# A change to a kernel

A Trainium2 kernel in raw Bass. Each change is traced through the code before it is run; then its result is given, and at the end why.

## The inputs

The reference program's inputs, by name, type and shape:

~~~text
x: float32 [128, 128, 128]
adj: float32 [128, 128]
L0_gnn_Wg0: float32 [128, 128]
L0_gnn_bg0: float32 [128]
L0_gnn_Wg1: float32 [128, 128]
L0_gnn_bg1: float32 [128]
L0_gnn_Wih: float32 [4, 512, 128]
L0_gnn_Whh: float32 [4, 512, 128]
L0_gnn_bih: float32 [4, 512]
L0_gnn_bhh: float32 [4, 512]
L1_gnn_W: float32 [128, 384]
L2_gnn_W1: float32 [256, 128]
L2_gnn_b1: float32 [256]
L2_gnn_g1: float32 [256]
L2_gnn_be1: float32 [256]
L2_gnn_W2: float32 [128, 256]
L2_gnn_b2: float32 [128]
L2_gnn_g2: float32 [128]
L2_gnn_be2: float32 [128]
L3_gnn_W: float32 [3, 128, 128]
L3_gnn_bias: float32 [128]
~~~

## The kernel

This version passes the check below. Parts that the changes do not touch are left out, as marked.

~~~python
from contextlib import ExitStack
import concourse.bass as bass
from concourse import mybir
ALU = mybir.AluOpType
ACT = mybir.ActivationFunctionType
AX = mybir.AxisListType
F32 = mybir.dt.float32
F32R = mybir.dt.float32r
BF16 = mybir.dt.bfloat16
P = 128
EPS = 1e-5
MASKED = -1e30
LANES = 3
LB = 8
LC = LB * P
HALF = LC // 2
GB = 4
GC = GB * P
# ... lines 19 to 21 left out
I, F, G, O = range(4)
# ... lines 23 to 154 left out
def wait_if(eng, sem, value):
    if not (isinstance(value, int) and value <= 0):
        eng.wait_ge(sem, value)
def gnn_stack(nc, x_sbd, adj, adjT, Wg0, bg0, Wg1, bg1, WihT, WhhT, bih, bhh, Wqkv, W1T, b1, g1, be1,
              W2T, b2, g2, be2, W3, bias3, out_tbd):
    B = x_sbd.shape[1]
    UNITS = B // LB
    GROUPS = B // GB
# ... lines 163 to 169 left out
    def units_of(lane):
        return (UNITS - lane + LANES - 1) // LANES
    def cycles(order, do):
        for at, (what, n, unit) in enumerate(order):
            do(at, what, n, unit, unit % LANES, unit // LANES)
    def groups(eng, order, do, pairs=2):
        for head in range(2 * pairs):
            for what, part, late in order:
                if head >= late:
                    do(what, part, head - late, (head - late) % 2)
        with eng.Fori(pairs, GROUPS // 2) as i:
            for head in range(2):
                for what, part, late in order:
                    do(what, part, i * 2 + (head - late), (head - late) % 2)
        for head in range(GROUPS, GROUPS + max(late for _, _, late in order)):
            for what, part, late in order:
                if late > head - GROUPS:
                    do(what, part, head - late, (head - late) % 2)
    def late_groups(eng, order, do):
        def head_of(head, at):
            for what, part, late in order:
                if not isinstance(head, int) or 0 <= head - late < GROUPS:
                    do(what, part, head - late, (at - late) % 4)
        warm = 8
        for head in range(warm):
            head_of(head, head)
        with eng.Fori(warm // 4, GROUPS // 4) as i:
            for at in range(4):
                head_of(i * 4 + at, at)
        for head in range(GROUPS, GROUPS + max(late for _, _, late in order)):
            head_of(head, head)
    ctx = ExitStack()
    with ctx:
        def sb(name, cols, dt=F32):
            return ctx.enter_context(nc.sbuf_tensor(name, [P, cols], dt))
        def sem(name):
            return ctx.enter_context(nc.semaphore(name))
        def lane_sems(name):
            return [sem(f"{name}_{s}") for s in range(LANES)]
# ... lines 209 to 212 left out
        banks = ctx.enter_context(nc.psum_tensor("banks", [P, 8, 512], F32))
        xs_all = sb("x_all", B * P)
        consts = sb("consts", 1024)
        mask = sb("mask", GC, BF16)
        ident_bf = sb("ident_bf", P, BF16)
        HOME = {("aggregate", 0): 7, ("attend", 0): 4, ("attend", 1): 4, ("attend", 2): 4, ("attend", 3): 4,
                ("back", 0): 4, ("first", 0): 6, ("first", 1): 5, ("keys", 0): 6, ("probT", 0): 4, ("probT", 1): 4,
                ("probT", 2): 6, ("probT", 3): 5, ("queries", 0): 7, ("turn", 0): 7, ("values", 0): 5}
        def home(what, part=0):
            return banks[:, HOME[(what, part)], :]
        class Area:
            def __init__(self, whole, at=0):
                self.whole, self.at = whole, at
            def take(self, cols):
                self.at += cols
                assert self.at <= self.whole.shape[1], (self.at, self.whole.shape)
                return self.whole[:, self.at - cols:self.at]
        def pair(pool, cols):
            return (pool.take(cols), pool.take(cols))
        def cut(hl, a, b):
# ... lines 233 to 239 stand in the diff
        bn_cols = c.take(16)
        bn_work = c.take(32)
        small = [c.take(6 * LB + 6 * LB) for _ in range(LANES)]
        maxes = c.take(GB * HEADS)
        shift_cols = c.take(2 * GB)
        hat_work = c.take(8)
        ones_sq = c.take(P)
        wqkv = sb("wqkv", 3 * P)[:, :]
        early = ExitStack()
        r = Area(early.enter_context(nc.sbuf_tensor("early_rounded", [P, LANES * 4 * LC + 2 * (7 * 4 + 1) * P + 4 * P],
                                                    F32R)))
        order = list(range(1, LANES)) + [0]
        mid_h = {lane: (pair(r, LC), pair(r, LC)) for lane in order}
        mid_r = [mid_h[lane][0] for lane in range(LANES)]
        h_r = [mid_h[lane][1] for lane in range(LANES)]
# ... lines 255 to 259 left out
        f = Area(early.enter_context(nc.sbuf_tensor("early_scratch", [P, LANES * 9 * HALF + 2 * P], F32)))
        x_in = [f.take(LC) for _ in range(LANES)]
        h_f = [f.take(LC) for _ in range(LANES)]
        gate_all = [f.take(4 * HALF) for _ in range(LANES)]
        gate_f = [[g[:, j * HALF:(j + 1) * HALF] for j in range(4)] for g in gate_all]
        cell_f = [f.take(HALF) for _ in range(LANES)]
        hs_f = [g[O] for g in gate_f]
        adjT_f, wg1_f = f.take(P), f.take(P)
        h1_f = [g[:, 0:LC] for g in gate_all]
        mid2_f = [g[:, LC:2 * LC] for g in gate_all]
        w = Area(xs_all)
# ... lines 271 to 277 left out
        CHUNK_BEHIND = {event: n for n, event in enumerate((
            ("gcn", 1, 0), ("gcn", 1, 1), ("gcn", 2, 0), ("gcn", 3, 0), ("gcn", 2, 1), ("gcn", 3, 1), ("gates",
            1, 0)))}
        def chunk(n):
            name, (hi, lo), k = CHUNKS[n]
            cols = slice(k * G4, (k + 1) * G4)
            return raw[name][:, cols], hi[:, cols], lo[:, cols]
# ... lines 285 to 295 stand in the diff
        agg_r = [pair(kept_r, GC) for _ in range(2)]
        mid = ExitStack()
        fm = Area(mid.enter_context(nc.sbuf_tensor("attention_scratch", [P, 18 * GC], F32)))
        xg, xT_f = fm.take(GC), fm.take(GC)
        q_f, k_f = fm.take(GC), fm.take(GC)
        prob = [fm.take(2 * HEADS * P) for _ in range(2)]
        probT = [fm.take(HEADS * P) for _ in range(GB)]
        vals = [fm.take(GB * HEADS * DH) for _ in range(2)]
        attT = fm.take(GC)
# ... lines 305 to 314 stand in the diff
        o_f = [f3.take(GC) for _ in range(2)]
        x2_back = [f3.take(GC) for _ in range(2)]
        hid_f = [[y3[u], y4[u]] for u in range(2)]
        late_small = f3.take(2 * 12 * 2 * GB)
        x2_away = nc.dram_tensor("x2_away", [P, B, P], F32, kind="Internal").ap()
        weights_in, lstm_weights_in, lstm_weights_lo = sem("weights_in"), sem("lstm_weights_in"), sem("lstm_weights_lo")
        mask_in, lstm_weights_hi = sem("mask_in"), sem("lstm_weights_hi")
        late_weights_in = sem("late_weights_in")
# ... lines 323 to 346 left out
        def each_batch(ap):
            return ap.unsqueeze(1).broadcast_to([P, LB // 2, P])
        def f32(ap):
            return ap.bitcast(F32)
        def by_batch(ap, n):
            return ap.rearrange("q (b t) -> q b t", b=n)
# ... lines 353 to 378 left out
        def bank(which, n):
            return banks[:, 4 * which + n, :]
# ... lines 381 to 385 left out
        def ln_statistics(dve, y, s, nb, work, base, done, negate=False):
# ... lines 387 to 390 left out
            dve.wait_ge(work, base + 1)
            nc.vector.tensor_tensor(d, st[:, :, 1], st[:, :, 4], ALU.subtract)
            nc.vector.scalar_tensor_tensor(out=m2, in0=st[:, :, 2], scalar=P * EPS, in1=st[:, :, 5],
                                           op0=ALU.add, op1=ALU.add).then_inc(work, 1)
            dve.wait_ge(work, base + 2)
            nc.vector.scalar_tensor_tensor(out=q, in0=d, scalar=0.25, in1=d, op0=ALU.mult, op1=ALU.mult)
            nc.vector.scalar_tensor_tensor(out=mean, in0=d, scalar=-0.5 if negate else 0.5, in1=st[:, :, 4],
                                           op0=ALU.mult, op1=ALU.subtract if negate else ALU.add).then_inc(work, 1)
            dve.wait_ge(work, base + 3)
            nc.vector.scalar_tensor_tensor(out=var, in0=m2, scalar=1.0 / P, in1=q,
                                           op0=ALU.mult, op1=ALU.add).then_inc(done, 1)
        def ln_moments(pool, s, nb, work, base, done):
            st, (d, m2, q, mean, var, half) = ln_cols(s, nb)
            pool.wait_ge(work, base + 1)
            nc.gpsimd.tensor_tensor(d, st[:, :, 1], st[:, :, 4], ALU.subtract)
            nc.gpsimd.tensor_tensor(m2, st[:, :, 2], st[:, :, 5], ALU.add).then_inc(work, 1)
            pool.wait_ge(work, base + 2)
            nc.gpsimd.tensor_tensor(half, d, minus_half[:, 0:nb], ALU.mult)
            nc.gpsimd.tensor_scalar(m2, m2, 1.0 / P, EPS, ALU.mult, ALU.add).then_inc(work, 1)
            pool.wait_ge(work, base + 3)
            nc.gpsimd.tensor_tensor(q, half, half, ALU.mult)
            nc.gpsimd.tensor_tensor(mean, half, st[:, :, 4], ALU.subtract).then_inc(work, 1)
            pool.wait_ge(work, base + 4)
            nc.gpsimd.tensor_tensor(var, m2, q, ALU.add).then_inc(done, 1)
# ... lines 415 to 445 left out
        adjk_made = sem("adjk_made")
        late_hi, late_lo = sem("late_hi"), sem("late_lo")
        agg_sums, agg_hi, agg_lo = sem("agg_sums"), sem("agg_hi"), sem("agg_lo")
        w1_sums, first_kept, bn1_done = half_sems("w1_sums"), half_sems("first_kept"), sem("bn1_done")
        bn_work_done, bn_var, bn_rstd = sem("bn_work_done"), sem("bn_var"), sem("bn_rstd")
        hid_kept = sem("hid_kept")
        w2_sums, z_kept, bn2_done = sem("w2_sums"), sem("z_kept"), sem("bn2_done")
# ... lines 453 to 459 stand in the diff
        def heads_of(ap):
            return ap.rearrange("q (h b j) -> q h b j", h=HEADS, b=GB // 2)
        def xcols(g, n=GC):
            if isinstance(g, int):
                return xs_all[:, g * n:(g + 1) * n]
            return xs_all[:, bass.ds(g * n, n)]
        def first_cols(m, g):
            if m == 0:
                return xcols(g)
# ... lines 469 to 474 stand in the diff
        @block.sync
        def _(sp):
            def load(dst, src, sem=weights_in):
                sp.dma_start(dst, src).then_inc(sem, 16)
            def weights_behind(unit):
                if unit == 2:
                    load(raw["ih"], WihT, lstm_weights_in)
# ... lines 482 to 484 left out
                    for turn in range(HEADS):
                        cols, at = slice(turn * P, (turn + 1) * P), turn * DH
                        load(raw["adj"][0:P - at, cols], adj[at:P, :], mask_in)
                        if turn:
# ... lines 489 to 493 left out
            load(raw["bg0"], bg0.unsqueeze(0).broadcast_to([P, P]))
            load(raw["bg1"], bg1.unsqueeze(0).broadcast_to([P, P]))
            ORDER = order_of(SP_ORDER)
            def do(at_event, what, n, unit, lane, rr):
                if what == "load":
                    wait_if(sp, norm_work[lane], rr * 5 - 3)
                    sp.dma_start(by_batch(x_in[lane], LB), x_sbd[:, batches_of(unit), :])\
                      .then_inc(x_loaded[lane], 16)
                    weights_behind(unit)
            cycles(ORDER, do)
            for lane in range(1, LANES):
# ... lines 505 to 511 stand in the diff
                sp.dma_start(bn_cols[:, 6 + j:7 + j], v.unsqueeze(1)).then_inc(late_weights_in, 16)
            def rows(g):
                return slice(g * GB, g * GB + GB) if isinstance(g, int) else bass.ds(g * GB, GB)
            def put_away(g):
                sp.wait_ge(x2_kept, g + 1)
                sp.dma_start(x2_away[:, rows(g), :], by_batch(x2_f, GB)).then_inc(x2_stored, 16)
            put_away(0)
            with sp.Fori(1, GROUPS) as g:
                put_away(g)
            def fetch(g, u):
                if isinstance(g, int) and g == 0:
                    sp.wait_ge(x2_stored, 16 * GROUPS)
                    sp.wait_ge(bn1_done, 2 * GROUPS)
                wait_if(sp, y3_made, g - 1)
                sp.dma_start(by_batch(x2_back[u], GB), x2_away[:, rows(g), :]).then_inc(x2_loaded[u], 16)
            def put(g, u):
                sp.wait_ge(out_ready, g + 1)
                sp.dma_start(out_tbd[:, rows(g), :], by_batch(o_f[u], GB)).then_inc(out_stored[u], 16)
            for g in range(6):
                fetch(g, g % 2)
            with sp.Fori(0, GROUPS // 2 - 3) as i:
# ... lines 533 to 535 left out
            for g in range(GROUPS - 6, GROUPS):
                put(g, g % 2)
            for u in range(2):
                sp.wait_ge(out_stored[u], 16 * (GROUPS // 2))
        LATE = 5 + 1 + 6
        @block.gpsimd
        def _(pool):
            nc.gpsimd.memset(ident, 0.0).then_inc(ident_zero, 1)
# ... lines 544 to 548 left out
            nc.gpsimd.affine_select(out=ident, in_=ident, compare_op=ALU.not_equal, fill=1.0, base=0,
                                    pattern=[[-1, P]], channel_multiplier=1).then_inc(ident_one, 1)
# ... lines 551 to 555 left out
            def do(at_event, what, n, unit, lane, rr):
# ... lines 557 to 560 left out
                if what == "statistics":
                    pool.wait_ge(variances[lane], rr + 1)
                    ln_rstd(lane, LB).then_inc(rstds[lane], 1)
            cycles(ORDER[:-1], do)
            do_unit = do
            def last_unit():
                cycles(ORDER[-1:], do_unit)
# ... lines 568 to 575 stand in the diff
                        pool.wait_ge(x1_kept[0], 1)
                        for lane in range(LANES):
                            pool.wait_ge(gate_sums[lane], units_of(lane) * NGATE)
                    if isinstance(g, int) and g == 2:
                        for lane in range(LANES):
                            pool.wait_ge(x1_kept[lane], units_of(lane))
                    wait_if(pool, x_turned, g)
# ... lines 583 to 590 left out
                if what == "padd":
                    pool.wait_ge(y_made, g + 1)
                    nc.gpsimd.tensor_tensor(y_f, y_f, xcols(g), ALU.add).then_inc(y_sums, 1)
# ... lines 594 to 604 left out
            def split_late_weights():
                for n, (name, (hi, lo)) in enumerate(splits2):
                    pool.wait_ge(late_hi, n + 1)
                    nc.gpsimd.tensor_tensor(lo, raw2[name], f32(hi), ALU.subtract).then_inc(late_lo, 1)
            groups(pool, [("rstd", 0, 4), ("copy", 0, 0), ("padd", 0, 3)], do, pairs=4)
# ... lines 610 to 615 left out
            def do(what, part, g, place):
                pool.wait_ge(late_var, g + 1)
                wait_if(pool, out_ready, g - 5)
                wait_if(pool, x3_kept, min(g - 1, GROUPS) if isinstance(g, int) else g - 1)
                _, _, _, mean, var, rstd = late_cols(place % 2)
                lo = GB if isinstance(g, int) and g >= GROUPS else 0
                hi = GB if isinstance(g, int) and g < 4 else 2 * GB
                nc.gpsimd.tensor_tensor(rstd[:, lo:hi], var[:, lo:hi], minus_half[:, lo:hi], ALU.pow)\
                  .then_inc(late_rstd, 1)
                pool.wait_ge(late_rstd, g + 1)
                if hi == GB:
                    nc.gpsimd.memset(shift_cols[:, (place % 2) * GB:(place % 2) * GB + GB], 0.0).then_inc(shift4, 1)
# ... lines 628 to 640 stand in the diff
                return nc.scalar.activation(dst, src, ACT.Copy)
            act.wait_ge(weights_in, 16 * NCONV)
            for name, (hi, _) in splits:
                copy(hi, raw[name]).then_inc(weights_hi, 1)
            act.wait_ge(rows_zero, 1)
            for row in (0, 32, 64):
                copy(bias0_rows[row:row + 1, :], raw["bg0"][row:row + 1, :]).then_inc(rows_hi, 1)
# ... lines 648 to 650 left out
            def weights_high(n):
                act.wait_ge(lstm_weights_in, 16 * NLSTM)
                whole, hi, _ = chunk(n)
                copy(hi, whole).then_inc(lstm_weights_hi, 1)
            ORDER = order_of(ACT_ORDER)
            def do(at_event, what, n, unit, lane, rr):
                if what == "gcn":
                    for half in range(2):
# ... lines 659 to 661 left out
                        sums = bank(bank_set(what, n, unit), (0, 2, 0, 2)[n] + half)
                        if n == 0:
                            copy(mid_r[lane][0][:, cols], sums).then_inc(gcn_hi[lane], 1)
                        elif n == 1:
                            nc.scalar.activation(h1_f[lane][:, cols], sums, ACT.Relu).then_inc(gcn_hi[lane], 1)
                        elif n == 2:
                            copy(mid2_f[lane][:, cols], sums).then_inc(gcn_hi[lane], 1)
                        else:
                            nc.scalar.activation(time_major(h_r[lane][0][:, cols]), turned(sums), ACT.Relu)\
                              .then_inc(gcn_hi[lane], 1)
                if what == "gates":
# ... lines 673 to 678 left out
                    for j, gate in enumerate(step[4]):
                        act.wait_ge(gate_sums[lane], rr * NGATE + gate_at[n] + j + 1)
                        at = (step[0] - 1) * 4 + gate
                        nc.scalar.activation(gate_f[lane][gate][:, 0:cols],
                                             bank(bank_set("lstm", n, unit), gate)[:, 0:cols],
                                             ACT.Tanh if gate == G else ACT.Sigmoid,
                                             bias=lstm_bias[:, at:at + 1]).then_inc(gates_open[lane], 1)
# ... lines 686 to 690 left out
            def with_weights(at_event, what, n, unit, lane, rr):
                do(at_event, what, n, unit, lane, rr)
# ... lines 693 to 695 left out
            def do(what, part, g, place):
                if what == "turned":
# ... lines 698 to 701 left out
                    copy(xT_f, home("turn")).then_inc(xT_kept, 1)
                    if isinstance(g, int) and g == 3:
                        act.wait_ge(late_weights_in, 16 * LATE)
                        for name, (hi, _) in splits2:
                            copy(hi, raw2[name]).then_inc(late_hi, 1)
# ... lines 707 to 714 left out
                if what == "values":
# ... lines 716 to 718 left out
                    copy(vals[place], home("values")).then_inc(v_kept, 1)
# ... lines 720 to 731 left out
                if what == "norm":
# ... lines 733 to 736 left out
                    for b in range(GB):
                        ins = nc.scalar.activation(x2_f[:, b * P:(b + 1) * P], y_f[:, b * P:(b + 1) * P], ACT.Identity,
                                                   bias=shift_cols[:, b:b + 1], scale=rstd[:, b:b + 1])
                    ins.then_inc(x2_kept, 1)
                if what == "aggregated":
# ... lines 742 to 744 left out
                    copy(agg_r[place][0], home("aggregate")).then_inc(agg_hi, 1)
                if what == "first":
                    act.wait_ge(w1_sums[part], g + 1)
                    copy(first_cols(part, g), home("first", part)).then_inc(first_kept[part], 1)
            groups(act, [("keys", 0, 1), ("exp", 0, 2), ("queries", 0, 1), ("exp", 1, 2), ("probT", 0, 2),
                          ("values", 0, 1), ("first", 0, 5), ("turned", 0, 0), ("probT", 1, 2), ("probT", 3, 2),
                          ("probT", 2, 2), ("aggregated", 0, 4), ("att", 0, 2), ("first", 1, 5), ("norm", 0, 3)], do, pairs=4)
            act.wait_ge(bn_work_done, 6)
            def hidden(i, u):
                g = i * 2 + u
                wait_if(act, w2_sums, g - 1)
                for m in range(2):
                    nc.scalar.activation(hid_f[u][m], first_cols(m, g), ACT.Relu, bias=bn_work[:, 14 + m:15 + m],
# ... lines 758 to 760 left out
            with act.Fori(1, GROUPS // 2) as i:
# ... lines 762 to 764 left out
            def do(what, part, g, place):
                if what == "scaled":
                    wait_if(act, z_turned, g)
                    nc.scalar.activation(z_f, xcols(g), ACT.Identity, bias=bn_work[:, 14:15],
                                         scale=bn_work[:, 10:11]).then_inc(z_scaled, 1)
                if what == "mixed":
                    act.wait_ge(mixed, g * GB + part + 1)
# ... lines 772 to 781 stand in the diff
                    _, _, _, _, _, rstd = late_cols(place % 2)
                    for b in range(GB):
                        at = (place % 2) * GB + b
                        ins = nc.scalar.activation(o_f[place % 2][:, b * P:(b + 1) * P],
# ... lines 786 to 793 stand in the diff
                dve.wait_ge(rows_zero, 2)
                for row in (0, 32):
                    nc.vector.memset(f32(ones_rows[row:row + 1, :]), 1.0).then_inc(rows_made, 1)
                dve.wait_ge(rows_hi, 5)
                for row, rows, whole in ((64, bias0_rows, raw["bg0"]), (32, bias1_rows, raw["bg1"]),
                                         (32, rowsum_rows, bank(0, 3)[:, 0:P])):
                    nc.vector.tensor_tensor(rows[row:row + 1, :], whole[row:row + 1, :], f32(rows[row:row + 1, :]),
                                            ALU.subtract).then_inc(rows_made, 1)
            def gate_bias():
                dve.wait_ge(lstm_weights_in, 16 * NLSTM)
                nc.vector.tensor_tensor(lstm_bias, bias_parts[:, 0:4 * SKIPS], bias_parts[:, 4 * SKIPS:8 * SKIPS],
                                        ALU.add).then_inc(consts_made, 1)
            def mask_parts():
                dve.wait_ge(mask_in, 16 * 8)
                dve.wait_ge(ident_one, 1)
                nc.vector.tensor_copy(ident_bf[:, :], ident)
                nc.vector.tensor_scalar(mask[:, :], raw["adj"], 0.0, MASKED, ALU.is_equal, ALU.mult)
            def weights_low(n):
                dve.wait_ge(lstm_weights_hi, n + 1)
                whole, hi, lo = chunk(n)
                nc.vector.tensor_tensor(lo, whole, f32(hi), ALU.subtract).then_inc(lstm_weights_lo, 1)
            bias_rows()
            ORDER = order_of(DVE_ORDER)
            def do(at_event, what, n, unit, lane, rr):
                if what == "gcn" and n in (0, 3):
                    for half in range(2):
# ... lines 820 to 822 left out
                        sums = bank(bank_set(what, n, unit), (0, 2, 0, 2)[n] + half)
                        if n == 0:
                            nc.vector.tensor_tensor(mid_r[lane][1][:, cols], sums, f32(mid_r[lane][0][:, cols]),
                                                    ALU.subtract).then_inc(gcn_lo[lane], 1)
                        else:
                            nc.vector.scalar_tensor_tensor(out=time_major(h_r[lane][1][:, cols]),
                                                           in0=turned(sums), scalar=0.0,
                                                           in1=f32(time_major(h_r[lane][0][:, cols])), op0=ALU.max,
                                                           op1=ALU.subtract).then_inc(gcn_lo[lane], 1)
                if what == "cell":
# ... lines 833 to 841 left out
                    else:
# ... lines 843 to 847 left out
                        nc.vector.tensor_tensor(cell, cell, gi, ALU.add).then_inc(cells[lane], 1)
# ... lines 849 to 863 left out
                if what == "residual":
                    for half in range(2):
                        cols = slice(half * HALF, (half + 1) * HALF)
                        dve.wait_ge(h_turned[lane], rr * 2 + half + 1)
                        nc.vector.tensor_tensor(h_f[lane][:, cols], x_in[lane][:, cols],
                                                bank(bank_set(what, n, unit), half), ALU.add)\
# ... lines 870 to 873 left out
                if what == "norm":
                    dve.wait_ge(rstds[lane], rr + 1)
                    ln_apply(xcols(unit, LC), h_f[lane], lane, LB).then_inc(x1_kept[lane], 1)
            def with_weights(at_event, what, n, unit, lane, rr):
                do(at_event, what, n, unit, lane, rr)
# ... lines 879 to 886 left out
            def hat_sums():
                dve.wait_ge(late_weights_in, 16 * LATE)
                dve.wait_ge(adjk_made, 3)
                nc.vector.tensor_tensor(nadj, nadj, ident, ALU.add)
                nc.vector.tensor_tensor(nadjT, nadjT, ident, ALU.add).then_inc(hat_work_done, 1)
                dve.wait_ge(hat_work_done, 1)
                nc.vector.tensor_reduce(out=hat_work[:, 0:1], in_=nadj, axis=AX.X, op=ALU.add)
                nc.vector.tensor_reduce(out=hat_work[:, 1:2], in_=nadjT, axis=AX.X, op=ALU.add)
                nc.vector.tensor_tensor(diag, nadj, ident, ALU.mult).then_inc(hat_work_done, 1)
                dve.wait_ge(hat_work_done, 2)
                nc.vector.tensor_reduce(out=hat_work[:, 2:3], in_=diag, axis=AX.X, op=ALU.add)
                nc.vector.tensor_tensor(hat_work[:, 3:4], hat_work[:, 0:1], hat_work[:, 1:2], ALU.add)\
# ... lines 899 to 902 left out
            def hat_scaled():
                dve.wait_ge(hat_pow, 1)
                nc.vector.tensor_scalar(diag, ident, hat_work[:, 5:6], None, ALU.mult).then_inc(hat_work_done, 1)
                nc.vector.tensor_scalar(nadjT, nadjT, hat_work[:, 5:6], None, ALU.mult).then_inc(hat_work_done, 1)
            def hat_made():
                dve.wait_ge(hat_work_done, 6)
                dve.wait_ge(hat_product, 1)
                nc.vector.tensor_tensor(raw2["hatT"], nadjT, home("aggregate")[:, 0:P], ALU.mult).then_inc(hat_turned, 1)
            def do(what, part, g, place):
                n = GB // 2 * HEADS
                score = banks[:, 0:HEADS, part * 2 * P:(part + 1) * 2 * P].rearrange("q h (b j) -> q h b j", b=GB // 2)
# ... lines 914 to 917 left out
                if what == "sub":
# ... lines 919 to 921 left out
                    nc.vector.tensor_tensor(heads_of(prob[part]), score,
                                            largest.unsqueeze(3).broadcast_to([P, HEADS, GB // 2, P]),
# ... lines 924 to 928 left out
                if what == "sum":
                    dve.wait_ge(exps[part], g + 1)
                    nc.vector.tensor_reduce(out=sums[place][:, part * n:(part + 1) * n].rearrange("q (b h) -> q h b", h=HEADS),
                                            in_=heads_of(prob[part]), axis=AX.X, op=ALU.add).then_inc(summed[part], 1)
                if what == "recip":
# ... lines 934 to 936 left out
                    nc.vector.reciprocal(rden, sums[place]).then_inc(inverted, 1)
                if what == "add":
# ... lines 939 to 941 left out
                    parts = [ap.rearrange("q (n d) -> q n d", d=DH) for ap in (y_f, home("back"))]
                    nc.vector.tensor_tensor(parts[0], parts[1], rden.unsqueeze(2).broadcast_to([P, GB * HEADS, DH]),
                                            ALU.mult).then_inc(y_made, 1)
                if what == "stats":
                    if isinstance(g, int) and g == 0:
                        for lane in range(LANES):
# ... lines 948 to 951 left out
                if what == "agg_low":
# ... lines 953 to 955 left out
                    nc.vector.tensor_tensor(agg_r[place][1], home("aggregate"), f32(agg_r[place][0]), ALU.subtract)\
                      .then_inc(agg_lo, 1)
                if what == "stats_of":
                    dve.wait_ge(first_kept[part], g + 1)
                    at = part * GROUPS * 6 + g * 6
                    dst = bn1_stats[:, at:at + 6] if isinstance(at, int) else bn1_stats[:, bass.ds(at, 6)]
                    nc.vector.bn_stats(dst, first_cols(part, g)).then_inc(bn1_done, 1)
            groups(dve, [("add", 0, 2), ("stats_of", 0, 5), ("stats_of", 1, 5), ("sum", 0, 1), ("stats", 0, 2),
                          ("sum", 1, 1), ("max", 0, 0), ("max", 1, 0), ("agg_low", 0, 3), ("recip", 0, 1),
                          ("sub", 0, 0), ("sub", 1, 0)], do, pairs=4)
            bn1_v = bn1_stats.rearrange("q (m g k) -> q m g k", m=2, k=6)
            dve.wait_ge(bn1_done, 2 * GROUPS)
# ... lines 968 to 972 left out
            nc.vector.tensor_tensor(bn_work[:, 4:6], mv[:, :, 0], bn_cols[:, 0:2], ALU.add).then_inc(bn_work_done, 1)
            nc.vector.tensor_scalar(bn_work[:, 6:8], mv[:, :, 1], EPS, None, ALU.add).then_inc(bn_var, 1)
# ... lines 975 to 984 left out
            nc.vector.tensor_tensor(bn_work[:, 14:16], bn_work[:, 16:18], bn_cols[:, 4:6], ALU.add)\
              .then_inc(bn_work_done, 1)
            def second_sums(i, u):
# ... lines 988 to 991 left out
                nc.vector.bn_stats(dst, banks[:, 4 + u, :]).then_inc(bn2_done, 1)
                nc.vector.tensor_copy(xcols(g), banks[:, 4 + u, :]).then_inc(z_kept, 1)
            with dve.Fori(0, GROUPS // 2) as i:
                for u in range(2):
                    second_sums(i, u)
            dve.wait_ge(bn2_done, GROUPS)
            nc.vector.bn_aggr(bn_work[:, 0:2], bn2_stats).then_inc(bn_work_done, 1)
            dve.wait_ge(bn_work_done, 7)
            nc.vector.tensor_tensor(bn_work[:, 4:5], bn_work[:, 0:1], bn_cols[:, 6:7], ALU.add)\
              .then_inc(bn_work_done, 1)
            nc.vector.tensor_scalar(bn_work[:, 6:7], bn_work[:, 1:2], EPS, None, ALU.add).then_inc(bn_var, 1)
# ... lines 1003 to 1006 left out
            dve.wait_ge(hid_kept, 2 * GROUPS)
# ... lines 1008 to 1010 left out
            nc.vector.scalar_tensor_tensor(out=bn_work[:, 14:15], in0=bn_work[:, 12:13], scalar=bn_work[:, 10:11],
                                           in1=bn_cols[:, 8:9], op0=ALU.mult, op1=ALU.add).then_inc(bn_work_done, 1)
            def statistics(k, third, fourth, place):
                st, d, m2, mean, var, _ = late_cols(place % 2)
# ... lines 1015 to 1019 left out
                nc.vector.scalar_tensor_tensor(out=m2, in0=st[:, :, 2], scalar=P * EPS, in1=st[:, :, 5],
                                               op0=ALU.add, op1=ALU.add).then_inc(late_work, 1)
                dve.wait_ge(late_work, k * 3 + 2)
                nc.vector.scalar_tensor_tensor(out=var, in0=d, scalar=0.25, in1=d, op0=ALU.mult, op1=ALU.mult)
                if third:
                    nc.vector.scalar_tensor_tensor(out=mean[:, 0:GB], in0=d[:, 0:GB], scalar=0.5, in1=st[:, 0:GB, 4],
                                                   op0=ALU.mult, op1=ALU.add)
# ... lines 1027 to 1031 left out
                nc.vector.tensor_tensor(var, m2, var, ALU.add).then_inc(late_var, 1)
            def add_third(g, place):
                st = late_cols(place % 2)[0]
                dve.wait_ge(z_turned, g + 1)
                wait_if(dve, late_rstd, g - 1)
                wait_if(dve, x3_kept, g - 1)
                dve.wait_ge(x2_loaded[place % 2], (g - place % 2) * 8 + 16)
                nc.vector.tensor_tensor(y3[place % 2], banks[:, 0, :], x2_back[place % 2], ALU.add)\
                  .then_inc(y3_made, 1)
                dve.wait_ge(y3_made, g + 1)
                for b in range(GB):
                    ins = nc.vector.bn_stats(st[:, b, :], y3[place % 2][:, b * P:(b + 1) * P])
# ... lines 1044 to 1052 stand in the diff
                return ins
# ... lines 1054 to 1060 stand in the diff
                                                  y3[place % 2][:, b * P:(b + 1) * P], mean[:, b:b + 1],
                                                  rstd[:, b:b + 1], ALU.subtract, ALU.mult)
                ins.then_inc(x3_kept, 1)
            def late_round(k, at):
                third = not isinstance(k, int) or k < GROUPS
                fourth = not isinstance(k, int) or k >= 4
                if fourth:
# ... lines 1068 to 1071 left out
                if not isinstance(k, int) or 1 <= k <= GROUPS:
# ... lines 1073 to 1076 left out
            with dve.Fori(2, GROUPS // 4) as i:
                for at in range(4):
                    late_round(i * 4 + at, at)
            for k in range(GROUPS, GROUPS + 4):
                late_round(k, k % 4)
        @block.tensor
        def _(pe):
            def banks_free(event):
# ... lines 1085 to 1087 left out
                lane, rr = unit % LANES, unit // LANES
# ... lines 1089 to 1102 left out
            def do(at_event, what, n, unit, lane, rr):
                banks_of = bank_set(what, n, unit)
                if what == "gcn":
                    for half in range(2):
# ... lines 1107 to 1115 left out
                        if n == 1:
                            pe.wait_ge(rows_zero, 2)
                            pe.wait_ge(rows_made, 5)
                            pe.matmul(by_batch(out, LB // 2), bias0_rows, each_batch(rowsum_rows), start=True, stop=False)
                            ins = mm3(pe, out, wg0_r, cut(mid_r[lane], half * HALF, (half + 1) * HALF), start=False)
                        else:
                            if n == 2:
                                pe.matmul(by_batch(out, LB // 2), ones_rows, each_batch(bias1_rows), start=True, stop=False)
# ... lines 1124 to 1155 left out
                if what == "residual":
                    banks_free(at_event)
                    pe.wait_ge(states[lane], rr * NSTEP + NSTEP)
                    for half in range(2):
                        for b in range(LB // 2):
                            state = batch_major(h_f[lane], half)[:, b, :]
                            ins = pe.transpose(bank(banks_of, half)[:, b * P:(b + 1) * P], state, ident)
                        ins.then_inc(h_turned[lane], 1)
            cycles(ORDER, do)
            pe.wait_ge(ones_made, 1)
            banks_free(len(ORDER))
            ATTENTION = [("aggregate", 0, 5), ("attend", 1, 3), ("attend", 0, 3), ("attend", 3, 3), ("attend", 2, 3),
                         ("first", 1, 6), ("keys", 0, 1), ("queries", 0, 1), ("back", 0, 3), ("values", 0, 1),
                         ("first", 0, 5), ("mask", 0, 1), ("probT", 0, 2), ("scores", 0, 1), ("turn", 0, 0),
                         ("probT", 1, 2), ("probT", 3, 2), ("probT", 2, 2)]
            DRAINED = {"turn": [xT_kept], "keys": [k_kept], "aggregate": [agg_lo], "queries": [q_kept], "values": [v_kept],
                       "back": [y_made], "probT": probT_kept, "first": first_kept, "attend": [att_kept] * GB}
            def bank_free(what, part, g):
                at = [v[0:2] for v in ATTENTION].index((what, part))
                behind = ATTENTION[at][2]
                for _ in range(10 * len(ATTENTION)):
# ... lines 1177 to 1183 left out
                    if isinstance(before, int) and not 0 <= before < GROUPS:
# ... lines 1185 to 1188 left out
            def do(what, part, g, place):
                if (what, part) in HOME:
                    bank_free(what, part, g)
                if what == "turn":
                    pe.wait_ge(xg_copied, g + 1)
                    for b in range(GB):
                        ins = pe.transpose(home(what)[:, b * P:(b + 1) * P], xg[:, b * P:(b + 1) * P], ident)
# ... lines 1196 to 1208 left out
                if what == "mask":
# ... lines 1210 to 1214 left out
                    for turn in range(HEADS):
                        for q in range(HEADS):
                            rows, out = slice(q * DH, (q + 1) * DH), (q + turn) % HEADS * DH
                            pe.matmul(by_batch(banks[out:out + DH, turn, :], GB), ident_bf[rows, rows],
                                      mask[rows, turn * P:(turn + 1) * P].unsqueeze(1).broadcast_to([DH, GB, P]),
                                      start=True, stop=False)
                if what == "scores":
                    pe.wait_ge(k_kept, g + 1)
                    pe.wait_ge(q_kept, g + 1)
                    for b in range(GB):
                        for h in range(HEADS):
                            rows, cols = slice(h * DH, (h + 1) * DH), slice(b * P, (b + 1) * P)
                            ins = pe.matmul(banks[:, h, cols], q_f[rows, cols], k_f[rows, cols], start=False,
                                            stop=b == GB - 1)
                    ins.then_inc(scores, 1)
                if what == "probT":
                    pe.wait_ge(exps[part // 2], g + 1)
                    for h in range(HEADS):
                        ins = pe.transpose(home(what, part)[:, h * P:(h + 1) * P],
                                           heads_of(prob[part // 2])[:, h, part % 2, :], ident)
                    ins.then_inc(prob_turned[part], 1)
                if what == "attend":
                    pe.wait_ge(v_kept, g + 1)
                    pe.wait_ge(probT_kept[part], g + 1)
                    for h in range(HEADS):
                        rows, of = slice(h * DH, (h + 1) * DH), (part * HEADS + h) * DH
                        ins = pe.matmul(banks[rows, HOME[(what, part)], part * P:(part + 1) * P],
                                        vals[place][:, of:of + DH], probT[part][:, h * P:(h + 1) * P],
                                        start=True, stop=True)
                    ins.then_inc(attended[part], 1)
                if what == "back":
                    pe.wait_ge(att_kept, g + 1)
                    for b in range(GB):
                        ins = pe.transpose(home(what)[:, b * P:(b + 1) * P], attT[:, b * P:(b + 1) * P], ident)
                    ins.then_inc(att_turned, 1)
                if what == "aggregate":
# ... lines 1251 to 1255 left out
                    for b in range(GB):
                        ins = pe.matmul(home(what)[:, b * P:(b + 1) * P], x2_f[:, b * P:(b + 1) * P], raw2["hatT"],
                                        start=True, stop=True)
                    ins.then_inc(agg_sums, 1)
                if what == "first":
# ... lines 1261 to 1263 left out
                    mm3(pe, home(what, part), cut(w1_r, part * P, (part + 1) * P), agg_r[place])\
                      .then_inc(w1_sums[part], 1)
            groups(pe, ATTENTION, do, pairs=4)
            pe.wait_ge(bn1_done, 2 * GROUPS)
            def second_layer(i, u):
                g = i * 2 + u
                wait_if(pe, z_kept, g - 1)
                for m in range(2):
                    pe.wait_ge(hid_kept, g * 2 + m + 1)
                    ins = pe.matmul(banks[:, 4 + u, :], raw2["w2"][:, m * P:(m + 1) * P], hid_f[u][m], start=m == 0,
# ... lines 1274 to 1277 left out
            with pe.Fori(1, GROUPS // 2) as i:
                for u in range(2):
                    second_layer(i, u)
            pe.wait_ge(bn2_done, GROUPS)
            pe.wait_ge(z_kept, GROUPS)
            def do(what, part, g, place):
                if what == "turn":
                    pe.wait_ge(z_scaled, g + 1)
                    wait_if(pe, y3_made, g)
# ... lines 1287 to 1313 stand in the diff
           L1_gnn_W, L2_gnn_W1, L2_gnn_b1, L2_gnn_g1, L2_gnn_be1, L2_gnn_W2, L2_gnn_b2, L2_gnn_g2, L2_gnn_be2,
           L3_gnn_W, L3_gnn_bias):
    import numpy as np
    import concourse.bacc as bacc
    from concourse.bass_utils import run_bass_kernel_spmd
    def gate_columns(a):
        return np.asarray(a).reshape(SKIPS * 4, P).T
    def halves(a):
        return np.asarray(a).reshape(2, P).T
    laid = {
# ... lines 1324 to 1333 left out
        'W3': np.asarray(L3_gnn_W).transpose(1, 0, 2).reshape(P, -1), 'bias3': L3_gnn_bias,
# ... lines 1335 to 1337 left out
    for name in _INS:
        a = np.ascontiguousarray(laid[name])
        arrays[f"in_{name}_dram"] = a
        args.append(nc.dram_tensor(f"in_{name}_dram", a.shape, mybir.dt.from_np(a.dtype), kind="ExternalInput").ap())
    shape = laid['x'].shape
    args.append(nc.dram_tensor("out_dram", shape, F32, kind="ExternalOutput").ap())
# ... lines 1344 to 1346 left out
~~~

## The check

Each version is built for the chip and then run in the instruction-level simulator with its race detector on. The run must end, and the outputs must be finite and agree with the reference within bounds. A version can fail by a data race, a semaphore race, a deadlock, NaN or inf, wrong values, a read of memory that it has not written, or a refusal by the build. The simulator fills memory that was never written with NaN and refuses most reads of bytes that still belong to an earlier tile.

## Change 1, to the kernel above

~~~diff
--- before.py
+++ after.py
@@ -233,7 +233,6 @@
             return (hl[0][:, a:b], hl[1][:, a:b])
         c = Area(consts)
         ident = c.take(P)
-        out_bias = c.take(1)
         lstm_bias = c.take(SKIPS * 4)
         bias_parts = c.take(2 * SKIPS * 4)
         minus_half = c.take(2 * LB)
@@ -285,11 +284,12 @@
         early.close()
         kept_r = Area(sb("kept_rounded", 4 * GC + 2 * 2 * P, F32R))
         w1_r = pair(kept_r, 2 * P)
-        assert kept_r.whole.shape[1] + 14 * P <= (LANES - 1) * 4 * LC
-        kept = Area(sb("kept_scratch", 14 * P + GROUPS * 18))
+        assert kept_r.whole.shape[1] + 15 * P <= (LANES - 1) * 4 * LC
+        kept = Area(sb("kept_scratch", 15 * P + GROUPS * 18))
         raw2 = {"w1": kept.take(2 * P), "w2": kept.take(2 * P), "w3": kept.take(3 * P), "hatT": kept.take(P),
                 "adjk": kept.take(3 * P)}
         nadj, nadjT, diag = kept.take(P), kept.take(P), kept.take(P)
+        out_bias = kept.take(P)
         splits2 = [("w1", w1_r)]
         bn1_stats = kept.take(GROUPS * 2 * 6)
         bn2_stats = kept.take(GROUPS * 6)
@@ -305,10 +305,11 @@
         rden, sums = fm.take(GB * HEADS), [fm.take(GB * HEADS) for _ in range(2)]
         y_f, x2_f = fm.take(GC), fm.take(GC)
         mid.close()
-        f3 = Area(sb("late_scratch", 21 * GC))
+        f3 = Area(sb("late_scratch", 24 * GC))
         first_all = sb("first_all", B * P)
         mix_f = [f3.take(GB * 3 * P) for _ in range(2)]
-        z_f, oT_f = f3.take(GC), f3.take(GC)
+        z_f = f3.take(GC)
+        rest_f = [f3.take(GC) for _ in range(4)]
         y3 = [f3.take(GC) for _ in range(2)]
         y4 = [f3.take(GC) for _ in range(2)]
         x3_f = [f3.take(GC) for _ in range(4)]
@@ -453,7 +454,7 @@
         z_scaled, z_turned, y3_made, y4_made = sem("z_scaled"), sem("z_turned"), sem("y3_made"), sem("y4_made")
         late_work, late_var, late_rstd, shift4 = sem("late_work"), sem("late_var"), sem("late_rstd"), sem("shift4")
         x3_kept, mixed, mixes_kept = sem("x3_kept"), sem("mixed"), sem("mixes_kept")
-        w3_sums, w3_kept, o_turned = sem("w3_sums"), sem("w3_kept"), sem("o_turned")
+        w3_sums, biased = sem("w3_sums"), sem("biased")
         x2_stored, x2_loaded = sem("x2_stored"), [sem(f"x2_loaded_{u}") for u in range(2)]
         out_ready, out_stored = sem("out_ready"), [sem(f"out_stored_{u}") for u in range(2)]
         NCONV, NLSTM = 5, 4
@@ -469,6 +470,9 @@
             if isinstance(g, int):
                 return first_all[:, g * GC:(g + 1) * GC]
             return first_all[:, bass.ds(g * GC, GC)]
+        NB = P // 2
+        def every_other(ap, first):
+            return ap.rearrange("q (n t) -> q n t", t=NB)[:, first:first + 3:2, :]
         def batches_of(unit):
             return slice(unit * LB, (unit + 1) * LB)
         block = ctx.enter_context(nc.Block())
@@ -505,7 +509,7 @@
                 sp.wait_ge(gate_sums[lane], units_of(lane) * NGATE)
             for dst, src in ((raw2["w1"], W1T), (raw2["w2"], W2T), (raw2["w3"], W3), (nadj, adj), (nadjT, adjT)):
                 sp.dma_start(dst, src).then_inc(late_weights_in, 16)
-            sp.dma_start(out_bias, bias3.unsqueeze(1)).then_inc(late_weights_in, 16)
+            sp.dma_start(out_bias, bias3.unsqueeze(0).broadcast_to([P, P])).then_inc(late_weights_in, 16)
             for j, v in enumerate((b1, g1, be1)):
                 sp.dma_start(bn_cols[:, 2 * j:2 * j + 2], v).then_inc(late_weights_in, 16)
             for j, v in enumerate((b2, g2, be2)):
@@ -568,8 +572,9 @@
             def mix_masks():
                 pool.wait_ge(late_weights_in, 16 * LATE)
                 for k, (comp, sign) in enumerate(((ALU.is_equal, 1), (ALU.is_gt, 1), (ALU.is_gt, -1))):
-                    nc.gpsimd.affine_select(out=raw2["adjk"][:, k * P:(k + 1) * P], in_=nadjT, compare_op=comp, fill=0.0,
-                                            base=0, pattern=[[-sign, P]], channel_multiplier=sign).then_inc(adjk_made, 1)
+                    nc.gpsimd.affine_select(out=raw2["adjk"][:, (2 - k) * P:(3 - k) * P], in_=nadjT, compare_op=comp,
+                                            fill=0.0, base=0, pattern=[[-sign, P]], channel_multiplier=sign)\
+                      .then_inc(adjk_made, 1)
             def do(what, part, g, place):
                 if what == "copy":
                     if isinstance(g, int) and g == 0:
@@ -628,13 +633,23 @@
                 else:
                     nc.gpsimd.tensor_tensor(shift_cols[:, (place % 2) * GB:(place % 2) * GB + GB],
                                             mean[:, GB:2 * GB], rstd[:, GB:2 * GB], ALU.mult).then_inc(shift4, 1)
+            def add_bias(g, place):
+                pool.wait_ge(x3_kept, g + 1)
+                wait_if(pool, y4_made, g - 3)
+                nc.gpsimd.tensor_tensor(by_batch(rest_f[place], GB), by_batch(x3_f[place], GB),
+                                        out_bias.unsqueeze(1).broadcast_to([P, GB, P]), ALU.add).then_inc(biased, 1)
             for head in range(8):
                 do("rstds", 0, head, head % 4)
+                if head:
+                    add_bias(head - 1, (head - 1) % 4)
             with pool.Fori(2, GROUPS // 4) as i:
                 for at in range(4):
                     do("rstds", 0, i * 4 + at, at)
+                    add_bias(i * 4 + (at - 1), (at - 1) % 4)
             for head in range(GROUPS, GROUPS + 4):
                 do("rstds", 0, head, head % 4)
+                if head == GROUPS:
+                    add_bias(GROUPS - 1, (GROUPS - 1) % 4)
         @block.scalar
         def _(act):
             def copy(dst, src):
@@ -772,10 +787,6 @@
                     wait_if(act, w3_sums, g - 1)
                     at = part * 3 * P
                     copy(mix_f[place % 2][:, at:at + 3 * P], banks[:, 2 + part, 0:3 * P]).then_inc(mixes_kept, 1)
-                if what == "sums":
-                    act.wait_ge(w3_sums, g + 1)
-                    wait_if(act, o_turned, g)
-                    nc.scalar.activation(oT_f, banks[:, 1, :], ACT.Identity, bias=out_bias).then_inc(w3_kept, 1)
                 if what == "norm":
                     act.wait_ge(shift4, g + 5)
                     wait_if(act, out_stored[place % 2], (g - place % 2) * 8)
@@ -786,8 +797,8 @@
                                                    y4[place % 2][:, b * P:(b + 1) * P], ACT.Identity,
                                                    bias=shift_cols[:, at:at + 1], scale=rstd[:, GB + b:GB + b + 1])
                     ins.then_inc(out_ready, 1)
-            late_groups(act, [("norm", 0, 6), ("sums", 0, 4), ("scaled", 0, 0), ("mixed", 0, 3), ("mixed", 1, 3), ("mixed", 2, 3),
-                              ("mixed", 3, 3)], do)
+            late_groups(act, [("mixed", 3, 4), ("scaled", 0, 0), ("mixed", 0, 3), ("mixed", 1, 3), ("mixed", 2, 3),
+                              ("norm", 0, 6)], do)
         @block.vector
         def _(dve):
             def bias_rows():
@@ -1044,9 +1055,11 @@
                 return ins
             def add_fourth(g, place):
                 st = late_cols(place % 2)[0]
-                dve.wait_ge(o_turned, g + 1)
+                dve.wait_ge(w3_sums, g + 1)
+                dve.wait_ge(biased, g + 1)
                 wait_if(dve, out_ready, g - 1)
-                nc.vector.tensor_tensor(y4[place % 2], banks[:, 6, :], x3_f[place], ALU.add).then_inc(y4_made, 1)
+                nc.vector.tensor_tensor(y4[place % 2], banks[:, (1, 6)[place % 2], :], rest_f[place], ALU.add)\
+                  .then_inc(y4_made, 1)
                 dve.wait_ge(y4_made, g + 1)
                 for b in range(GB):
                     ins = nc.vector.bn_stats(st[:, GB + b, :], y4[place % 2][:, b * P:(b + 1) * P])
@@ -1054,7 +1067,7 @@
             def norm_third(g, place):
                 _, _, _, mean, _, rstd = late_cols(place % 2)
                 dve.wait_ge(late_rstd, g + 1)
-                wait_if(dve, y4_made, g - 3)
+                wait_if(dve, biased, g - 3)
                 wait_if(dve, mixed, (g - 3) * GB)
                 for b in range(GB):
                     ins = nc.vector.tensor_scalar(x3_f[place][:, b * P:(b + 1) * P],
@@ -1287,27 +1300,30 @@
                     for b in range(GB):
                         ins = pe.transpose(banks[:, 0, b * P:(b + 1) * P], z_f[:, b * P:(b + 1) * P], ident)
                     ins.then_inc(z_turned, 1)
-                if what == "mix":
+                if what == "upper":
                     pe.wait_ge(x3_kept, g + 1)
                     wait_if(pe, mixes_kept, (g - 1) * GB + part + 1)
-                    pe.matmul(banks[:, 2 + part, 0:3 * P], x3_f[place][:, part * P:(part + 1) * P], raw2["adjk"],
-                              start=True, stop=True).then_inc(mixed, 1)
+                    mine = x3_f[place][0:NB, part * P:(part + 1) * P]
+                    out, table = banks[:, 2 + part, 0:3 * P], raw2["adjk"][0:NB, :]
+                    pe.matmul(out[:, 0:P], mine, table[:, 0:P], start=True, stop=False)
+                    pe.matmul(every_other(out, 2), mine, every_other(table, 2), start=False, stop=False)
+                if what == "lower":
+                    mine = x3_f[place][NB:P, part * P:(part + 1) * P]
+                    out, table = banks[:, 2 + part, 0:3 * P], raw2["adjk"][NB:P, :]
+                    pe.matmul(every_other(out, 3), mine, every_other(table, 3), start=False, stop=False)
+                    pe.matmul(out[:, NB:NB + P], mine, table[:, NB:NB + P], start=False, stop=True).then_inc(mixed, 1)
                 if what == "sums":
-                    pe.wait_ge(mixes_kept, g * GB + GB)
-                    wait_if(pe, w3_kept, g)
-                    mixes = mix_f[place % 2].rearrange("q (b k t) -> q b k t", b=GB, k=3)
-                    for k in range(3):
-                        ins = pe.matmul(by_batch(banks[:, 1, :], GB), raw2["w3"][:, k * P:(k + 1) * P],
-                                        mixes[:, :, k, :], start=k == 0, stop=k == 2)
+                    wait_if(pe, y4_made, g - 1)
+                    for b in range(GB):
+                        pe.wait_ge(mixes_kept, g * GB + b + 1)
+                        mix = mix_f[place % 2][:, b * 3 * P:(b + 1) * 3 * P]
+                        for k in range(3):
+                            ins = pe.matmul(banks[:, (1, 6)[place % 2], b * P:(b + 1) * P],
+                                            mix[:, (2 - k) * P:(3 - k) * P],
+                                            raw2["w3"][:, k * P:(k + 1) * P], start=k == 0, stop=k == 2)
                     ins.then_inc(w3_sums, 1)
-                if what == "back":
-                    pe.wait_ge(w3_kept, g + 1)
-                    wait_if(pe, y4_made, g)
-                    for b in range(GB):
-                        ins = pe.transpose(banks[:, 6, b * P:(b + 1) * P], oT_f[:, b * P:(b + 1) * P], ident)
-                    ins.then_inc(o_turned, 1)
-            late_groups(pe, [("sums", 0, 4), ("mix", 0, 3), ("mix", 1, 3), ("mix", 2, 3), ("mix", 3, 3), ("back", 0, 4),
-                             ("turn", 0, 0)], do)
+            late_groups(pe, [("upper", 0, 3), ("lower", 3, 4), ("upper", 1, 3), ("lower", 0, 3), ("upper", 2, 3), ("lower", 1, 3),
+                             ("upper", 3, 3), ("lower", 2, 3), ("sums", 0, 4), ("turn", 0, 0)], do)
 _INS = ['x', 'adj', 'adjT', 'Wg0', 'bg0', 'Wg1', 'bg1', 'WihT', 'WhhT', 'bih', 'bhh', 'Wqkv', 'W1T', 'b1', 'g1', 'be1',
         'W2T', 'b2', 'g2', 'be2', 'W3', 'bias3']
 def kernel(x, adj, L0_gnn_Wg0, L0_gnn_bg0, L0_gnn_Wg1, L0_gnn_bg1, L0_gnn_Wih, L0_gnn_Whh, L0_gnn_bih, L0_gnn_bhh,
~~~

### Trace

1. The hunks in order.
 - `out_bias` leaves `consts` (1 column). It is taken from `kept` as `[P, P]`, so `kept_scratch` and the assert go from 14P to 15P.
 - `late_scratch` goes from 21 to 24 GC; `oT_f` goes and four `rest_f` come.
 - Semaphores `w3_kept` and `o_turned` go; `biased` comes.
 - `every_other` views 64-column blocks.
 - The bias DMA is now a row broadcast.
 - `adjk` block k is stored at `2 - k`.
 - Pool gains `add_bias` (reads `x3_f`, writes `rest_f`).
 - ACT loses "sums", moves `("mixed", 3)` to late 4 and puts "norm" last.
 - DVE `add_fourth` reads bank 1 or 6 plus `rest_f`; `norm_third` waits on `biased`.
 - PE "mix" becomes "upper" and "lower" on 64 rows each; "sums" writes node-major output into bank 1 or 6; "back" goes.

2. Areas. `raw2` is 2+2+3+1+3 = 11P, the three nadj buffers make 14P, and `out_bias` makes 15P. The stats take 12+6 = 18 per group, so `kept` is exact. The assert gives 2560 + 1920 = 4480 <= 8192. `f3` holds 6 + 1 + 4 + 2 + 2 + 4 + 2 + 2 = 23 GC plus 192 columns, within 24.
 In bytes the late layout is 1042·B + 73984, counting `xs_all`, `first_all`, the constants, both kept areas and `f3`. The early layout is 512·B + 144128. B must be a multiple of 16 for the loops to come out whole. At B = 128 late is 207360 and early is 209664, so the passing early layout is the larger, and both share the omitted allocations. A smaller B leaves more room. At B = 144 the early layout alone would pass 208 KiB. Space closes.

3. Does the moved `out_bias` land on bytes still in use? It sits at columns 4352 to 4480 from the start of the early area, inside lane 2's part (4096 to 8192; lane order is 1, 2, 0). SP waits `gate_sums[lane], units_of(lane) * NGATE` for lanes 1 and 2 before these DMAs. `nadjT` at 4096 to 4224 is loaded into the same lane behind the same wait. `LATE = 5 + 1 + 6` still counts one bias DMA. Pool's `mix_masks` waits `16 * LATE` before any `add_bias`, so the bytes are written first.

4. Does the shifted late area meet attention data? `x3_f` is now GC 15 to 18 of `f3`, over `x2_f` near 16 to 17, which a DMA reads. SP waits `x2_stored, 16 * GROUPS` before the first fetch. DVE waits `x2_loaded` in `add_third` before it writes any `x3_f`. `y3`/`y4`, used as `hid_f`, cover `probT[3]`, `vals` and `attT`. ACT writes them after `bn_work_done, 6`, which stands behind `bn1_done` and so behind the last "first" matmul. `first_all` still starts beyond the 18 GC of attention scratch. Its first write at head 5 follows Pool's `x1_kept` waits at g == 2. This closes.

5. Mask table. The affine value is sign·(p − col). Block 0 (columns 0 to 127) holds k=2, col > p; block 1 holds k=1, p > col; block 2 holds the diagonal. In 64-column pieces 0 to 5, rows 0 to 63 are nonzero only in 0, 1, 2, 4. Rows 64 to 127 are nonzero only in 1, 2, 3, 5. "upper" writes 0, 1 and then `2:5:2` = 2, 4. "lower" writes `3:6:2` = 3, 5 and then `out[:, NB:NB + P]` = 1, 2. Every nonzero piece is covered.

6. Are the accumulate flags right? The first upper matmul has `start=True`. The Trainium skill's PSUM page says that this clears the bits of the whole 2 KiB bank over the written quadrants. M is 128, so all four quadrants are cleared. Pieces 2 and 4 have clear bits and are overwritten. Pieces 3 and 5 likewise. Pieces 1 and 2 have set bits and lower adds. No other start enters that bank before ACT's copy, since upper of the next group waits `mixes_kept >= (g-1)*GB + part + 1`. The shapes match: 64 × 128 stationary, `[64, 2, 64]` moving, `[128, 2, 64]` out, at row starts 0 and 64.

7. Row tiles may run concurrently, and the skill warns that two row tiles may not write one bank × quadrant together. Do upper p and lower p meet? The issue order in a head is upper0 (bank 2), lower3 of the group before (5), upper1 (3), lower0 (2), upper2 (4), lower1 (3), upper3 (5), lower2 (4), sums. Neighbours always differ in bank. Between upper p and lower p stand two matmuls of upper p+1 on the same rows. Matmuls start and complete in program order, by the TensorE page. Lower p therefore starts after the second of those two has started, a full 128-column stream after upper p's last stream. For part 3, sums and turn, where they run, stand between on the full array. At head 3 lower3 is skipped, and upper1 still stands between upper0 and lower0. The pairing holds.

8. Counts of `mixed` and `mixes_kept`. Per head PE signals lower3 of g−1, then lower0, 1, 2 of g, so the count rises in group order. ACT's list has the same order, so its wait `g * GB + part + 1` names the right bank. `mix_f[place % 2]` is rewritten after `w3_sums >= g-1`, when sums of g−2 is done.

9. "sums". The operand `mix[:, (2-k)*P:(3-k)*P]` holds mask k as features × nodes. The product with `w3` block k is nodes × outputs, which is what "back" gave. Each b's start clears bits only after the former b has finished. The bank is 1 or 6 by g's parity, and `y4_made >= g-1` means that the bank of g−2 has been read. The first use, with no wait, follows `bn2_done`/`z_kept` and hence the whole attention phase. Bias now runs along the free columns, so the row broadcast is right.

10. `rest_f[place]`: Pool writes for g after `y4_made >= g-3`, so g−4 is read. DVE reads after `biased >= g+1`. `x3_f` of g−4 is rewritten after `biased >= g-3` and `mixed >= (g-3)*GB`. Pool trips: heads 0 to 7 give 0 to 6, the loop gives 7 to GROUPS−2 with place 3 at `at = 0`, and head GROUPS gives GROUPS−1. Nothing is skipped. The operation is elementwise in SBUF, so no Q7 core reads another's partitions.

11. A cycle? Lines 1068 to 1076, which call the DVE pieces, are left out; their order inside a round is unseen. Take round k. `add_fourth(k-4)` needs sums(k−4), whose PE head needs x3 of k−3 and y4 of k−6. The upper3 in that head needs ACT's `("mixed", 3)` of k−4, first in ACT's head k, fed by lower3 just issued. `scaled(k)` needs turn(k−1). ACT's norm(k−6), now last, needs mixed parts of k−3 and `shift4 >= k-1`, hence Pool's round k−2. `add_bias(k-1)` needs x3 of k−1 and y4 of k−5, while DVE in round k needs only `biased >= k-3`. `add_third(k)` needs turn(k) and its fetch. If that fetch follows put(k−6), the put needs norm(k−6) only. Every edge goes to earlier work.

12. Tail. PE's maximum late is 4, so head GROUPS+3 runs lower3 and sums of GROUPS−1. ACT's reach is GROUPS+5 for norm. Pool's last rstds and DVE's last rounds are unchanged. No printed wait names `w3_kept` or `o_turned` any more.

13. Weighing: no certain fault was found. The riskiest new access is lower p adding into the bank that upper p has just written from another row tile. The interleaved list beginning `("upper", 0, 3), ("lower", 3, 4), ("upper", 1, 3), ("lower", 0, 3)` closes it, with the bank-wide clear for pieces 3 and 5. The forecast is a pass; the remaining doubt lies in the unseen DVE round and in how strictly row tiles on one bank are judged.

Verdict before the run: it passes the check (chance of passing: 80 in 100).

### Result

The version failed with a data race.

~~~text
PsumBankConflict: PSUM bank conflict (core 0): PE WRITE(banks) and the earlier PE WRITE(banks) both use PSUM bank 2, partitions 0-31, and nothing orders them: the earlier instruction is PE instruction #6592 and engine PE is only synchronized with PE instructions through #6586. PSUM collision: two Tensor Engine matmuls from different row tiles (stationary operands at SBUF partitions 0 and 64, tiling mode 64x128) write the same PSUM bank quadrant (partitions 0-127 and 0-127) without ordering. The PE array runs different row tiles of one tiling mode concurrently; on trn2 this is NRT error 1004 (PSUM_COLLISION) at 4 or more fp32 columns per matmul and silently wrong sums at 1-2 columns.
Prior Instruction I-12848 :  PE Matmult out=[dt.float32@banks_set+1152:[[4096, 128], [128, 2], [1, 64]]] in=[dt.float32@kept_scratch_set+1152:[[2496, 64], [128, 2], [1, 64]], dt.float32@late_scratch_set+7680:[[12288, 64], [1, 128]]] start_tensor_calc=False stop_tensor_calc=False tile_size=(64, 128) tile_position=(0, 0) 
Current Instruction I-12852 :  PE Matmult out=[dt.float32@banks_set+1216:[[4096, 128], [128, 2], [1, 64]]] in=[dt.float32@kept_scratch_set+160960:[[2496, 64], [128, 2], [1, 64]], dt.float32@late_scratch_set+794112:[[12288, 64], [1, 128]]] start_tensor_calc=False stop_tensor_calc=False tile_size=(64, 128) tile_position=(64, 0) 
~~~

## Trying a fix

Both instructions of the message are PE matmuls into bank 2, which begins at column 1024. The prior one, I-12848, writes from 1152, pieces 2 and 4: the second matmul of "upper" for part 0, on rows 0 to 63. The current one, I-12852, writes from 1216, pieces 3 and 5: the first of "lower" for part 0, on rows 64 to 127. The change's split of "mix" set this off. "lower" has no wait, so PE is synchronized only through #6586. Step 7 took the interleaved upper 1 for an order, but queue order does not keep row tiles apart. Every part's pair has the slip. The repair needs a completion count from each "upper", awaited by its "lower". The return to "upper" is already ordered through `mixed` and `mixes_kept`.

~~~diff
--- before.py
+++ after.py
@@ -455,5 +455,5 @@
         late_work, late_var, late_rstd, shift4 = sem("late_work"), sem("late_var"), sem("late_rstd"), sem("shift4")
         x3_kept, mixed, mixes_kept = sem("x3_kept"), sem("mixed"), sem("mixes_kept")
-        w3_sums, biased = sem("w3_sums"), sem("biased")
+        w3_sums, biased, uppers = sem("w3_sums"), sem("biased"), sem("uppers")
         x2_stored, x2_loaded = sem("x2_stored"), [sem(f"x2_loaded_{u}") for u in range(2)]
         out_ready, out_stored = sem("out_ready"), [sem(f"out_stored_{u}") for u in range(2)]
@@ -1307,6 +1307,8 @@
                     out, table = banks[:, 2 + part, 0:3 * P], raw2["adjk"][0:NB, :]
                     pe.matmul(out[:, 0:P], mine, table[:, 0:P], start=True, stop=False)
-                    pe.matmul(every_other(out, 2), mine, every_other(table, 2), start=False, stop=False)
+                    pe.matmul(every_other(out, 2), mine, every_other(table, 2), start=False, stop=False)\
+                      .then_inc(uppers, 1)
                 if what == "lower":
+                    pe.wait_ge(uppers, g * GB + part + 1)
                     mine = x3_f[place][NB:P, part * P:(part + 1) * P]
                     out, table = banks[:, 2 + part, 0:3 * P], raw2["adjk"][NB:P, :]
~~~

Upper parts are issued in order 0 to 3 within each group, so count `g * GB + part + 1` names exactly the matching upper, for lower 3 in the next head too. The awaited matmul is always earlier in PE's queue, so no cycle arises. Later increments come from the same engine after the counted ones. The change removed two semaphores and added one, so one more restores the former total. The main remaining risk is a fault in the unseen DVE round. Chance of passing: 88 in 100.

The patched version passed the check.

The pass confirms that a completion wait from each "upper" to its "lower" satisfies the check; the patched version was not run on a chip. The patch cures the fault. It keeps the split, the list order and the node-major sums. No run tested the wait for each part separately. The printed code shows no other place to mend.

## Why change 1 failed

The deciding rule is in the message and in the Trainium skill's PSUM page: different row tiles may not write one bank at the same time, and software must synchronize them. A semaphore wait on the first tile's last write is such an order. Before the change one "mix" matmul covered all rows of a part, so there was no second row tile to order.

Whether these two would overlap on a chip was not run. The skill gives error 1004 or wrong sums for an overlap.

The trace in hindsight. Step 7 went wrong. It asked the right question about the right pair, then closed it with "Lower p therefore starts after the second of those two has started, a full 128-column stream after upper p's last stream" and "The pairing holds." A later start does not say that upper p has finished its PSUM writes before lower p begins its own. The TensorE page also describes a drain after the last column and overlap between row tiles, so a distance in issue order is no completion order.

The PSUM page's demand for synchronization, set against a "lower" branch with no `wait_ge` at all, would have shown the fault. Its note that TensorE's queue order makes writes land in issue order has to be read with its separate warning on row tiles. The patched version adds that wait and leaves the issue order as it was.

Step 13 repeated the error by naming the interleaved list as what closes the risk. The layout in steps 2 and 4 and the pieces in step 5 agree with the message.

To carry over. When matmuls of different row tiles of one tiling mode write one PSUM bank in the same 32-partition quadrants, even in disjoint columns as in the reported pair, look between the two writes for an explicit drain, or for a wait before the second tile's first write that stands behind the completion of the first tile's last write, directly or through another engine. Matmuls to other banks issued in between do not count as that order.
